# A change to a kernel

A Trainium2 kernel in Tile for eight cores. Each change is traced through the code before it is run; then its result is given, and at the end why.

## The inputs

From the reference program:

~~~python
kernel_name = 'mk_adaln_d1_jaxref_r8_4649f5'
~~~

The reference program's inputs, by name, type and shape, before any split over the cores:

~~~text
L0_attn_x: bfloat16 [4, 512, 256]
L0_attn_attn_norm_w: bfloat16 [256]
L0_attn_ffn_norm_w: bfloat16 [256]
L0_attn_w_qkv: bfloat16 [768, 256]
L0_attn_w_o: bfloat16 [256, 256]
L0_attn_w_up: bfloat16 [1024, 256]
L0_attn_w_down: bfloat16 [256, 512]
L0_ffn_Wg: bfloat16 [704, 256]
L0_ffn_Wu: bfloat16 [704, 256]
L0_ffn_Wd: bfloat16 [256, 704]
L0_ffn_Wr: bfloat16 [8, 256]
L0_ffn_Ag: bfloat16 [8, 16, 256]
L0_ffn_Bg: bfloat16 [8, 704, 16]
L0_ffn_Au: bfloat16 [8, 16, 256]
L0_ffn_Bu: bfloat16 [8, 704, 16]
L0_ffn_Ad: bfloat16 [8, 16, 704]
L0_ffn_Bd: bfloat16 [8, 256, 16]
L0_c: bfloat16 [4, 256]
L0_wmod: bfloat16 [256, 1536]
~~~

## The kernel

This version passes the check below.

~~~python
import ml_dtypes
import numpy as np
from concourse import mybir
from concourse.bass import MemoryType
BF = mybir.dt.bfloat16
F32 = mybir.dt.float32
F16 = mybir.dt.float16
ALU = mybir.AluOpType
ACT = mybir.ActivationFunctionType
AX = mybir.AxisListType
NEG = -1.0e30
EPS = 1e-5
def input_shard_spec():
    return {
        "L0_attn_x": (("core_a", "core_b"), "hbm", None),
        "L0_c": (("core_a", "core_b"), None),
    }
def _consts():
    p = np.arange(128)
    ident = np.eye(128)
    mask_qk = np.where(p[None, :] > p[:, None], NEG, 0.0)
    mask_kq = mask_qk.T
    half = (p // 4) % 2
    inv = 1.0 / 10000.0 ** ((p % 4) * 2 / 8.0)
    ang = inv[:, None] * p[None, :]
    cos = np.cos(ang)
    sin = np.sin(ang) * np.where(half == 1, 1.0, -1.0)[:, None]
    pm = ((p[:, None] // 8) % 4 == np.arange(4)[None, :]).astype(np.float64)
    iota = np.tile(np.repeat(np.arange(8.0), 16), (128, 1))
    bfc = np.concatenate([ident, mask_qk, mask_kq], 1).astype(ml_dtypes.bfloat16)
    f32c = np.concatenate([cos, sin, pm, iota], 1).astype(np.float32)
    return bfc, f32c
def kernel(tc, ins, outs):
    nc = tc.nc
    V, S, G, T = nc.vector, nc.scalar, nc.gpsimd, nc.tensor
    out = outs[0]
    bfc, f32c = _consts()
    cb_d = nc.inline_tensor(bfc, name="cbf")
    cf_d = nc.inline_tensor(f32c, name="cf32")
    with (
        tc.sbuf_pool(name="w", bufs=1) as W,
        tc.sbuf_pool(name="a", bufs=1) as A,
        tc.sbuf_pool(name="r", bufs=3) as R,
        tc.psum_pool(name="ps", bufs=2) as P,
        nc.allow_non_contiguous_dma(reason="small loads"),
    ):
        def wt(name, shape, dt=BF):
            return W.tile(shape, dt, name=name)
        def at(name, shape, dt=BF):
            return A.tile(shape, dt, name=name)
        x_sb = wt("x_sb", [128, 2, 256])
        nc.sync.dma_start(out=x_sb[:], in_=ins["L0_attn_x"][:, :, :].rearrange("o (b p) d -> p (o b) d", p=128))
        cbf = wt("cbf", [128, 384])
        nc.scalar.dma_start(out=cbf[:], in_=cb_d[:, :])
        cT = wt("cT", [128, 2])
        nc.gpsimd.dma_start(out=cT[:], in_=ins["L0_c"][:, :].rearrange("o (k p) -> p (o k)", p=128))
        nw = wt("nw", [128, 4])
        nc.gpsimd.dma_start(out=nw[:, 0:2], in_=ins["L0_attn_attn_norm_w"][:].rearrange("(k p) -> p k", p=128))
        nc.gpsimd.dma_start(out=nw[:, 2:4], in_=ins["L0_attn_ffn_norm_w"][:].rearrange("(k p) -> p k", p=128))
        wmod = wt("wmod", [128, 2, 1536])
        nc.sync.dma_start(out=wmod[:], in_=ins["L0_wmod"][:, :].rearrange("(k p) n -> p k n", p=128))
        cf = wt("cf", [128, 388], F32)
        nc.scalar.dma_start(out=cf[:], in_=cf_d[:, :])
        def load(name, key, shape, pat, **kw):
            t = wt(name, shape)
            nc.sync.dma_start(out=t[:], in_=ins[key][:, :].rearrange(pat, **kw))
            return t
        qkv_n = load("qkv_n", "L0_attn_w_qkv", [128, 6, 256], "(c p) h -> p c h", p=128)
        wo_n = load("wo_n", "L0_attn_w_o", [128, 2, 256], "(c p) h -> p c h", p=128)
        up_n = load("up_n", "L0_attn_w_up", [128, 8, 256], "(c p) h -> p c h", p=128)
        dn_n = load("dn_n", "L0_attn_w_down", [128, 2, 512], "(c p) h -> p c h", p=128)
        def load704(name, key, eng):
            t = wt(name, [128, 6, 256])
            eng.dma_start(out=t[:, 0:5, :], in_=ins[key][0:640, :].rearrange("(c p) h -> p c h", p=128))
            eng.dma_start(out=t[0:64, 5, :], in_=ins[key][640:704, :])
            return t
        wg_n = load704("wg_n", "L0_ffn_Wg", nc.sync)
        wu_n = load704("wu_n", "L0_ffn_Wu", nc.sync)
        wd_n = load("wd_n", "L0_ffn_Wd", [128, 2, 704], "(c p) h -> p c h", p=128)
        ag_n = wt("ag_n", [128, 256])
        nc.sync.dma_start(out=ag_n[:], in_=ins["L0_ffn_Ag"][:, :, :].rearrange("e r d -> (e r) d"))
        au_n = wt("au_n", [128, 256])
        nc.sync.dma_start(out=au_n[:], in_=ins["L0_ffn_Au"][:, :, :].rearrange("e r d -> (e r) d"))
        wr_n = wt("wr_n", [8, 256])
        nc.sync.dma_start(out=wr_n[:], in_=ins["L0_ffn_Wr"][:, :])
        ad_n = wt("ad_n", [128, 704])
        nc.sync.dma_start(out=ad_n[:], in_=ins["L0_ffn_Ad"][:, :, :].rearrange("e r d -> (e r) d"))
        def loadB(name, key):
            t = wt(name, [128, 6, 8, 16])
            for c in range(6):
                n = 128 if c < 5 else 64
                nc.gpsimd.dma_start(out=t[0:n, c], in_=ins[key][:, c * 128:c * 128 + n, :].rearrange("e f r -> f e r"))
            return t
        bg_n = loadB("bg_n", "L0_ffn_Bg")
        bu_n = loadB("bu_n", "L0_ffn_Bu")
        bd_n = wt("bd_n", [128, 2, 8, 16])
        for c in range(2):
            nc.gpsimd.dma_start(out=bd_n[:, c], in_=ins["L0_ffn_Bd"][:, c * 128:c * 128 + 128, :].rearrange("e f r -> f e r"))
        ident = cbf[:, 0:128]
        cosT, sinT, pm, iota = cf[:, 0:128], cf[:, 128:256], cf[:, 256:260], cf[:, 260:388]
        idh = wt("idh", [128, 128], F16)
        V.tensor_copy(idh[:], ident)
        mhalf = wt("mhalf", [128, 1], F32)
        G.memset(mhalf[:], -0.5)
        nwf = wt("nwf", [128, 4], F32)
        V.tensor_copy(nwf[:], nw[:])
        flip = [0]
        def trans(dst, srcs, scale=None, mult=None):
            n = sum(s.shape[0] for s in srcs)
            k = srcs[0].shape[1]
            pt = P.tile([128, 1024], BF, name="tp")
            o = 0
            for s in srcs:
                T.transpose(pt[0:k, o:o + s.shape[0]], s, ident[0:s.shape[0], 0:s.shape[0]])
                o += s.shape[0]
            if scale is not None:
                V.tensor_scalar(dst, pt[0:k, 0:n], scale, None, ALU.mult)
            elif mult is not None:
                V.tensor_scalar(dst, pt[0:k, 0:n], mult, None, ALU.mult)
            else:
                flip[0] ^= 1
                if flip[0]:
                    S.copy(dst, pt[0:k, 0:n])
                else:
                    V.tensor_copy(dst, pt[0:k, 0:n])
        th = at("th", [128, 2], F32)
        S.activation(th[:], cT[:], ACT.Tanh, scale=0.5)
        sc = at("sc", [128, 2], F32)
        V.tensor_scalar(sc[:], th[:], 1.0, 0.5, ALU.add, ALU.mult)
        V.tensor_tensor(sc[:], sc[:], cT[:], ALU.mult)
        shi = at("shi", [128, 2])
        V.tensor_copy(shi[:], sc[:])
        slo = at("slo", [128, 2])
        V.tensor_tensor(slo[:], sc[:], shi[:], ALU.subtract)
        shb = at("shb", [128, 4, 128])
        for k in range(2):
            V.tensor_copy(shb[:, k], shi[:, k:k + 1].to_broadcast([128, 128]))
            V.tensor_copy(shb[:, 2 + k], slo[:, k:k + 1].to_broadcast([128, 128]))
        mod = at("mod", [128, 6, 256], F32)
        for n in range(3):
            mp = P.tile([128, 512], F32, name="mm")
            for i in range(4):
                T.matmul(mp[:], lhsT=shb[:, i], rhs=wmod[:, i % 2, n * 512:n * 512 + 512], start=i == 0, stop=i == 3)
            S.copy(mod[:, 2 * n:2 * n + 2].rearrange("p a b -> p (a b)"), mp[:])
        mc = P.tile([128, 512], F32, name="mm")
        for j, n in enumerate((3, 4)):
            for kc in range(2):
                for i in range(2):
                    T.matmul(mc[:, 2 * j + kc:2 * j + kc + 1], lhsT=wmod[:, i, n * 256 + kc * 128:n * 256 + kc * 128 + 128],
                             rhs=shi[:, i:i + 1], start=i == 0, stop=i == 1)
        modc = at("modc", [128, 4], F32)
        V.tensor_copy(modc[:, 0:2], mc[:, 0:2])
        V.tensor_scalar(modc[:, 2:4], mc[:, 2:4], 1.0, None, ALU.add)
        sa, ga, gb = mod[:, 0], mod[:, 2], mod[:, 5]
        ca1 = at("ca1", [128, 256], F32)
        V.tensor_scalar(ca1[:], mod[:, 1], 1.0, None, ALU.add)
        gs = {}
        for nm, g in (("ga", ga), ("gb", gb)):
            sg = R.tile([128, 256], F32, name="sg")
            V.tensor_scalar(sg[:], g, 0.0, 2.0, ALU.is_ge, ALU.mult)
            ab = R.tile([128, 256], F32, name="ab")
            V.scalar_tensor_tensor(ab[:], g, -1.0, g, ALU.mult, ALU.max)
            V.tensor_scalar(ab[:], ab[:], 0.25, None, ALU.max)
            gt = at(nm, [128, 256], F32)
            V.scalar_tensor_tensor(gt[:], sg[:], 1.0, ab[:], ALU.subtract, ALU.mult)
            gs[nm] = gt
        def rstd(dst, var, eps):
            t = R.tile([128, 1], F32, name="ve")
            V.tensor_scalar(t[:], var, eps[0], eps[1], ALU.mult, ALU.add)
            G.tensor_tensor(dst, t[:], mhalf[:], ALU.pow)
        def lnorm(dst, src, b):
            st = R.tile([128, 6], F32, name="st")
            V.bn_stats(st[:], src)
            mv = R.tile([128, 2], F32, name="mv")
            V.bn_aggr(mv[:], st[:])
            rs = R.tile([128, 1], F32, name="rs")
            rstd(rs[:], mv[:, 1:2], (1.0, EPS))
            V.tensor_scalar(dst, src, mv[:, 0:1], rs[:], ALU.subtract, ALU.mult)
        def rms(dst, src):
            jk = R.tile([128, 256], F32, name="jk")
            ss = R.tile([128, 1], F32, name="ss")
            S.activation(jk[:], src, ACT.Square, accum_out=ss[:])
            rs = R.tile([128, 1], F32, name="rs")
            rstd(rs[:], ss[:], (1.0 / 256, EPS))
            V.tensor_scalar(dst, src, rs[:], None, ALU.mult)
        def totrans(dst, src_b):
            pt = P.tile([128, 1024], F16, name="tp")
            for kc in range(2):
                T.transpose(pt[:, kc * 128:kc * 128 + 128], src_b[:, kc * 128:kc * 128 + 128], idh[:])
            return pt
        h = at("h", [128, 2, 256], F32)
        hT = at("hT", [128, 2, 256], F16)
        for b in range(2):
            xn = R.tile([128, 256], F32, name="xn")
            lnorm(xn[:], x_sb[:, b], b)
            V.tensor_tensor(xn[:], xn[:], ca1[:], ALU.mult)
            V.tensor_tensor(h[:, b], xn[:], sa, ALU.add)
            hn = R.tile([128, 256], F16, name="hn")
            rms(hn[:], h[:, b])
            pt = totrans(None, hn)
            for kc in range(2):
                V.tensor_scalar(hT[:, kc, b * 128:b * 128 + 128], pt[:, kc * 128:kc * 128 + 128], nwf[:, kc:kc + 1], None, ALU.mult)
        qkvT = at("qkvT", [128, 2, 768])
        for kc in range(2):
            trans(qkvT[:, kc], [qkv_n[:, c, kc * 128:kc * 128 + 128] for c in range(6)])
        rotT = at("rotT", [128, 2, 512])
        for kc in range(2):
            a = qkvT[:, kc, 0:512].rearrange("p (h s d) -> p h s d", s=2, d=4)
            r = rotT[:, kc].rearrange("p (h s d) -> p h s d", s=2, d=4)
            for s in range(2):
                G.tensor_copy(r[:, :, s], a[:, :, 1 - s])
        qkT = at("qkT", [128, 4, 256], F16)
        for c in range(4):
            pa = P.tile([128, 512], F32, name="mm")
            for w, o in ((qkvT, 0), (rotT, 256)):
                for kc in range(2):
                    T.matmul(pa[:, o:o + 256], lhsT=w[:, kc, c * 128:c * 128 + 128], rhs=hT[:, kc], start=kc == 0, stop=kc == 1)
            t1 = R.tile([128, 2, 128], F32, name="t1")
            V.tensor_tensor(t1[:], pa[:, 0:256].rearrange("p (b t) -> p b t", b=2), cosT.unsqueeze(1).to_broadcast([128, 2, 128]), ALU.mult)
            t2 = R.tile([128, 2, 128], F32, name="t2")
            V.tensor_tensor(t2[:], pa[:, 256:512].rearrange("p (b t) -> p b t", b=2), sinT.unsqueeze(1).to_broadcast([128, 2, 128]), ALU.mult)
            V.tensor_tensor(qkT[:, c], t1[:].rearrange("p b t -> p (b t)"), t2[:].rearrange("p b t -> p (b t)"), ALU.add)
        v9 = at("v9", [128, 2, 32, 9], F16)
        G.memset(v9[:], 1.0)
        for b in range(2):
            pv = P.tile([128, 512], F32, name="mm")
            for kc in range(2):
                T.matmul(pv[:, 0:256], lhsT=hT[:, kc, b * 128:b * 128 + 128], rhs=qkvT[:, kc, 512:768], start=kc == 0, stop=kc == 1)
            S.copy(v9[:, b, :, 0:8], pv[:, 0:256].rearrange("p (h d) -> p h d", d=8))
        mqk = at("mqk", [128, 4, 2, 4, 128], F16)
        for c in range(4):
            for j in range(4):
                V.tensor_scalar(mqk[:, c, :, j], qkT[:, c].rearrange("p (b t) -> p b t", b=2), pm[:, j:j + 1], None, ALU.mult)
        mk4 = cbf[:, 128:256].unsqueeze(1).to_broadcast([128, 4, 128])
        mq4 = cbf[:, 256:384].unsqueeze(1).to_broadcast([128, 4, 128])
        nm = at("nm", [128, 2, 32])
        ctxT = at("ctxT", [128, 2, 256], F16)
        woT = at("woT", [128, 2, 256])
        for kc in range(2):
            trans(woT[:, kc], [wo_n[:, c, kc * 128:kc * 128 + 128] for c in range(2)])
        upT = at("upT", [128, 2, 1024])
        for kc in range(2):
            trans(upT[:, kc], [up_n[:, c, kc * 128:kc * 128 + 128] for c in range(8)])
        dnT = at("dnT", [128, 4, 256])
        trans(dnT[:].rearrange("p a b -> p (a b)"), [dn_n[:, o, f * 128:f * 128 + 128] for f in range(4) for o in range(2)])
        x2 = at("x2", [128, 2, 256], F32)
        x2T = at("x2T", [128, 2, 256], F16)
        for b in range(2):
            ts = slice(b * 128, b * 128 + 128)
            pT = R.tile([128, 32, 128], F16, name="pT", bufs=2)
            for c in range(2):
                for g2 in range(2):
                    s1 = P.tile([128, 2, 512], F32, name="s")
                    for gi in range(2):
                        g = g2 * 2 + gi
                        ps = slice(32 * g, 32 * g + 32)
                        T.matmul(s1[:, gi], lhsT=ident, rhs=mk4, start=True, stop=False)
                        T.matmul(s1[:, gi], lhsT=qkT[ps, c, ts], rhs=mqk[ps, 2 + c, b], start=False, stop=True)
                    h0 = c * 16 + g2 * 8
                    V.tensor_reduce(nm[:, b, h0:h0 + 8], s1[:].rearrange("p a (j k) -> p (a j) k", k=128), AX.X, ALU.max, negate=True)
            for c in range(2):
                for g2 in range(2):
                    s2 = P.tile([128, 2, 512], F32, name="s")
                    for gi in range(2):
                        g = g2 * 2 + gi
                        ps = slice(32 * g, 32 * g + 32)
                        T.matmul(s2[:, gi], lhsT=ident, rhs=mq4, start=True, stop=False)
                        for j in range(4):
                            hh = c * 16 + g * 4 + j
                            T.matmul(s2[:, gi, j * 128:j * 128 + 128], lhsT=nm[:, b, hh:hh + 1].to_broadcast([128, 128]), rhs=ident, start=False, stop=False)
                        T.matmul(s2[:, gi], lhsT=qkT[ps, 2 + c, ts], rhs=mqk[ps, c, b], start=False, stop=True)
                    h0 = c * 16 + g2 * 8
                    S.activation(pT[:, h0:h0 + 8].rearrange("p a k -> p (a k)"), s2[:].rearrange("p a k -> p (a k)"), ACT.Exp, scale=8 ** -0.5)
            cx = P.tile([128, 512], F32, name="mm")
            for hh in range(32):
                T.matmul(cx[:, hh * 9:hh * 9 + 9], lhsT=pT[:, hh], rhs=v9[:, b, hh], start=True, stop=True)
            cx3 = cx[:, 0:288].rearrange("p (h d) -> p h d", d=9)
            rc = R.tile([128, 32, 1], F32, name="rc")
            V.reciprocal(rc[:], cx3[:, :, 8:9])
            cn = R.tile([128, 256], F16, name="cn")
            V.tensor_tensor(cn[:].rearrange("p (h d) -> p h d", d=8), cx3[:, :, 0:8], rc[:].to_broadcast([128, 32, 8]), ALU.mult)
            pt = totrans(None, cn)
            V.tensor_copy(ctxT[:, :, ts], pt[:, 0:256].rearrange("p (k t) -> p k t", k=2))
            po = P.tile([128, 512], F32, name="mm")
            for kc in range(2):
                T.matmul(po[:, 0:256], lhsT=ctxT[:, kc, ts], rhs=woT[:, kc], start=kc == 0, stop=kc == 1)
            V.tensor_tensor(x2[:, b], h[:, b], po[:, 0:256], ALU.add)
            hn = R.tile([128, 256], F16, name="hn")
            rms(hn[:], x2[:, b])
            pt = totrans(None, hn)
            for kc in range(2):
                V.tensor_scalar(x2T[:, kc, ts], pt[:, kc * 128:kc * 128 + 128], nwf[:, 2 + kc:3 + kc], None, ALU.mult)
        gT = at("gT", [128, 2, 704])
        uT = at("uT", [128, 2, 704])
        for dst, src in ((gT, wg_n), (uT, wu_n)):
            for kc in range(2):
                trans(dst[:, kc], [src[0:(128 if c < 5 else 64), c, kc * 128:kc * 128 + 128] for c in range(6)])
        arT = at("arT", [128, 2, 264])
        for kc in range(2):
            ks = slice(kc * 128, kc * 128 + 128)
            trans(arT[:, kc], [ag_n[:, ks], au_n[:, ks], wr_n[:, ks]])
        bgT = at("bgT", [128, 704])
        buT = at("buT", [128, 704])
        for dst, src in ((bgT, bg_n), (buT, bu_n)):
            trans(dst[:], [src[0:(128 if c < 5 else 64), c].rearrange("p e r -> p (e r)") for c in range(6)], mult=2.0)
        wdT = at("wdT", [128, 6, 256])
        trans(wdT[:, 0:4].rearrange("p a b -> p (a b)"), [wd_n[:, o, f * 128:f * 128 + 128] for f in range(4) for o in range(2)])
        trans(wdT[:, 4], [wd_n[:, o, 512:640] for o in range(2)])
        trans(wdT[0:64, 5], [wd_n[:, o, 640:704] for o in range(2)])
        adT = at("adT", [128, 6, 128])
        trans(adT[:, 0:5].rearrange("p a b -> p (a b)"), [ad_n[:, f * 128:f * 128 + 128] for f in range(5)])
        trans(adT[0:64, 5], [ad_n[:, 640:704]])
        bdT = at("bdT", [128, 256])
        trans(bdT[:], [bd_n[:, c].rearrange("p e r -> p (e r)") for c in range(2)], mult=2.0)
        aT = at("aT", [128, 4, 256], F16)
        for f in range(4):
            pg = P.tile([128, 512], F32, name="mm")
            for o, fo in ((0, f), (256, 4 + f)):
                for kc in range(2):
                    T.matmul(pg[:, o:o + 256], lhsT=upT[:, kc, fo * 128:fo * 128 + 128], rhs=x2T[:, kc], start=kc == 0, stop=kc == 1)
            sg = R.tile([128, 256], F32, name="slu")
            S.activation(sg[:], pg[:, 0:256], ACT.Silu)
            V.scalar_tensor_tensor(aT[:, f], sg[:], 2.0 ** -6, pg[:, 256:512], ALU.mult, ALU.mult)
        x3 = at("x3", [128, 2, 256], F32)
        h2T = at("h2T", [128, 2, 256], F16)
        lg = at("lg", [128, 2, 8], F32)
        oh = at("oh", [128, 2, 2, 128])
        ow = at("ow", [128, 2, 2, 128])
        for b in range(2):
            ts = slice(b * 128, b * 128 + 128)
            pd = P.tile([128, 512], F32, name="mm")
            for f in range(4):
                T.matmul(pd[:, 0:256], lhsT=aT[:, f, ts], rhs=dnT[:, f], start=f == 0, stop=f == 3)
            t = R.tile([128, 256], F32, name="t3")
            V.scalar_tensor_tensor(t[:], pd[:, 0:256], 64.0, x2[:, b], ALU.mult, ALU.add)
            V.tensor_tensor(t[:], t[:], gs["ga"][:], ALU.mult)
            V.tensor_tensor(x3[:, b], t[:], x_sb[:, b], ALU.add)
            hn = R.tile([128, 256], F16, name="hn")
            lnorm(hn[:], x3[:, b], b)
            pt = totrans(None, hn)
            for kc in range(2):
                V.tensor_scalar(h2T[:, kc, ts], pt[:, kc * 128:kc * 128 + 128], modc[:, 2 + kc:3 + kc], modc[:, kc:kc + 1], ALU.mult, ALU.add)
            pl = P.tile([128, 512], F32, name="mm")
            for kc in range(2):
                T.matmul(pl[:, 0:8], lhsT=h2T[:, kc, ts], rhs=arT[:, kc, 256:264], start=kc == 0, stop=kc == 1)
            V.tensor_copy(lg[:, b], pl[:, 0:8])
            m8 = R.tile([128, 8], F32, name="m8")
            V.max(m8[:], lg[:, b])
            ix = R.tile([128, 8], mybir.dt.uint32, name="ix")
            V.max_index(ix[:], m8[:], lg[:, b])
            ixf = R.tile([128, 8], F32, name="ixf")
            V.tensor_copy(ixf[:], ix[:])
            for k in range(2):
                V.tensor_scalar(oh[:, b, k], iota, ixf[:, k:k + 1], None, ALU.is_equal)
            d8 = R.tile([128, 8], F32, name="d8")
            V.tensor_scalar(d8[:], m8[:], m8[:, 0:1], None, ALU.subtract)
            t8 = R.tile([128, 8], F32, name="t8")
            S.activation(t8[:], d8[:], ACT.Tanh, scale=0.5)
            u8 = R.tile([128, 8], F32, name="u8")
            V.tensor_scalar(u8[:], t8[:], -1.0, 1.0, ALU.mult, ALU.add)
            V.reciprocal(u8[:], u8[:])
            e8 = R.tile([128, 8], F32, name="e8")
            V.scalar_tensor_tensor(e8[:], t8[:], 1.0, u8[:], ALU.add, ALU.mult)
            sm = R.tile([128, 1], F32, name="sm")
            V.tensor_reduce(sm[:], e8[:], AX.X, ALU.add)
            V.reciprocal(sm[:], sm[:])
            V.tensor_scalar(e8[:, 0:2], e8[:, 0:2], sm[:], None, ALU.mult)
            for k in range(2):
                V.tensor_scalar(ow[:, b, k], iota, ixf[:, k:k + 1], e8[:, k:k + 1], ALU.is_equal, ALU.mult)
        zT = at("zT", [128, 2, 256])
        pz = P.tile([128, 512], F32, name="mm")
        for i in range(2):
            for kc in range(2):
                T.matmul(pz[:, i * 256:i * 256 + 256], lhsT=arT[:, kc, i * 128:i * 128 + 128], rhs=h2T[:, kc], start=kc == 0, stop=kc == 1)
        S.copy(zT[:].rearrange("p a b -> p (a b)"), pz[:])
        mw = at("mw", [128, 2, 256])
        zm = at("zm", [128, 2, 2, 256])
        for src, wh in ((oh, 0), (ow, 1)):
            pm2 = P.tile([128, 512], F32, name="mm")
            for b in range(2):
                for k in range(2):
                    T.matmul(pm2[:, k * 256 + b * 128:k * 256 + b * 128 + 128], lhsT=src[:, b, k], rhs=ident, start=True, stop=True)
            if wh:
                S.copy(mw[:].rearrange("p a b -> p (a b)"), pm2[:])
            else:
                for i in range(2):
                    V.tensor_tensor(zm[:, i], pm2[:].rearrange("p (k t) -> p k t", k=2), zT[:, i].unsqueeze(1).to_broadcast([128, 2, 256]), ALU.mult)
        hb = at("hb", [128, 6, 256])
        hs = at("hs", [128, 6, 512])
        for f in range(6):
            n = 128 if f < 5 else 64
            fs = slice(f * 128, f * 128 + n)
            pb = P.tile([128, 512], F32, name="mm")
            for i, w in enumerate((gT, uT)):
                for kc in range(2):
                    T.matmul(pb[0:n, i * 256:i * 256 + 256], lhsT=w[:, kc, fs], rhs=h2T[:, kc], start=kc == 0, stop=kc == 1)
            sg = R.tile([128, 256], F32, name="slu")
            S.activation(sg[0:n], pb[0:n, 0:256], ACT.Silu)
            V.tensor_tensor(hb[0:n, f], sg[0:n], pb[0:n, 256:512], ALU.mult)
            pk = P.tile([128, 2, 512], F32, name="s")
            for i, (w, lb) in enumerate(((gT, bgT), (uT, buT))):
                for kc in range(2):
                    T.matmul(pk[0:n, i], lhsT=w[:, kc, fs], rhs=h2T[:, kc].unsqueeze(1).to_broadcast([128, 2, 256]), start=kc == 0, stop=False)
                T.matmul(pk[0:n, i], lhsT=lb[:, fs], rhs=zm[:, i].rearrange("p k t -> p (k t)"), start=False, stop=True)
            sk = R.tile([128, 512], F32, name="slk")
            S.activation(sk[0:n], pk[0:n, 0], ACT.Silu)
            V.tensor_tensor(hs[0:n, f], sk[0:n], pk[0:n, 1], ALU.mult)
        pzd = P.tile([128, 512], F32, name="mm")
        for f in range(6):
            n = 128 if f < 5 else 64
            T.matmul(pzd[:], lhsT=adT[0:n, f], rhs=hs[0:n, f], start=f == 0, stop=f == 5)
        zd = at("zd", [128, 2, 256])
        V.tensor_tensor(zd[:].rearrange("p a b -> p (a b)"), pzd[:], mw[:].rearrange("p a b -> p (a b)"), ALU.mult)
        mine = at("mine", [128, 2, 256])
        every = at("every", [128, 8, 512])
        for b in range(2):
            ts = slice(b * 128, b * 128 + 128)
            pf = P.tile([128, 512], F32, name="mm")
            for f in range(6):
                n = 128 if f < 5 else 64
                T.matmul(pf[:, 0:256], lhsT=hb[0:n, f, ts], rhs=wdT[0:n, f], start=f == 0, stop=False)
            for k in range(2):
                T.matmul(pf[:, 0:256], lhsT=zd[:, k, ts], rhs=bdT[:], start=False, stop=k == 1)
            t = R.tile([128, 256], F32, name="t3")
            V.tensor_tensor(t[:], pf[:, 0:256], gs["gb"][:], ALU.mult)
            V.tensor_tensor(mine[:, b], t[:], x3[:, b], ALU.add)
        with tc.collective(replica_groups=[list(range(8))], shared_outs=[every[:]], sems=1) as cc:
            (recv,) = cc.sems
            cc.remote_dma_broadcast_einops(every[:], mine[:].rearrange("p a b -> p (a b)"), remote_sem=recv, repeat="R p f -> S p R f")
            cc.wait_inc(recv, 16, acquire=[every[:]])
        nc.sync.dma_start(out=out[:, :, :].rearrange("b (h k p) d -> p (b h) k d", h=2, k=2), in_=every[:].rearrange("p r (k d) -> p r k d", k=2))
~~~

## The check

Each version is built for the chip and then run in the instruction-level simulator with its race detector on. The run must end, and the outputs must be finite and agree with the reference within bounds. A version can fail by a data race, a semaphore race, a deadlock, NaN or inf, wrong values, a read of memory that it has not written, or a refusal by the build. The simulator fills memory that was never written with NaN and refuses most reads of bytes that still belong to an earlier tile. Tile gives a tile its slot at its first write; tiles of one tag take their slots in the order in which the code first writes them, while other ready work may be reordered; a deadlock over slots is found when the kernel is built.

## Change 1, to the kernel above

~~~diff
--- before.py
+++ after.py
@@ -18,8 +18,10 @@
 def _consts():
     p = np.arange(128)
     ident = np.eye(128)
-    mask_qk = np.where(p[None, :] > p[:, None], NEG, 0.0)
-    mask_kq = mask_qk.T
+    p32 = np.arange(32)
+    tri = np.where(p32[None, :] > (p % 32)[:, None], NEG, 0.0)
+    i32 = (p32[None, :] == (p % 32)[:, None]) * 1.0
+    ones = np.ones((128, 128))
     half = (p // 4) % 2
     inv = 1.0 / 10000.0 ** ((p % 4) * 2 / 8.0)
     ang = inv[:, None] * p[None, :]
@@ -27,7 +29,7 @@
     sin = np.sin(ang) * np.where(half == 1, 1.0, -1.0)[:, None]
     pm = ((p[:, None] // 8) % 4 == np.arange(4)[None, :]).astype(np.float64)
     iota = np.tile(np.repeat(np.arange(8.0), 16), (128, 1))
-    bfc = np.concatenate([ident, mask_qk, mask_kq], 1).astype(ml_dtypes.bfloat16)
+    bfc = np.concatenate([ident, tri, i32, ones], 1).astype(ml_dtypes.bfloat16)
     f32c = np.concatenate([cos, sin, pm, iota], 1).astype(np.float32)
     return bfc, f32c
 def kernel(tc, ins, outs):
@@ -50,7 +52,7 @@
             return A.tile(shape, dt, name=name)
         x_sb = wt("x_sb", [128, 2, 256])
         nc.sync.dma_start(out=x_sb[:], in_=ins["L0_attn_x"][:, :, :].rearrange("o (b p) d -> p (o b) d", p=128))
-        cbf = wt("cbf", [128, 384])
+        cbf = wt("cbf", [128, 320])
         nc.scalar.dma_start(out=cbf[:], in_=cb_d[:, :])
         cT = wt("cT", [128, 2])
         nc.gpsimd.dma_start(out=cT[:], in_=ins["L0_c"][:, :].rearrange("o (k p) -> p (o k)", p=128))
@@ -231,9 +233,9 @@
         for c in range(4):
             for j in range(4):
                 V.tensor_scalar(mqk[:, c, :, j], qkT[:, c].rearrange("p (b t) -> p b t", b=2), pm[:, j:j + 1], None, ALU.mult)
-        mk4 = cbf[:, 128:256].unsqueeze(1).to_broadcast([128, 4, 128])
-        mq4 = cbf[:, 256:384].unsqueeze(1).to_broadcast([128, 4, 128])
-        nm = at("nm", [128, 2, 32])
+        tri, i32, ones = cbf[:, 128:160], cbf[:, 160:192], cbf[:, 192:320]
+        nm = at("nm", [128, 2, 2, 4, 4])
+        dg = at("dg", [128, 2, 8, 4, 32])
         ctxT = at("ctxT", [128, 2, 256], F16)
         woT = at("woT", [128, 2, 256])
         for kc in range(2):
@@ -245,32 +247,48 @@
         trans(dnT[:].rearrange("p a b -> p (a b)"), [dn_n[:, o, f * 128:f * 128 + 128] for f in range(4) for o in range(2)])
         x2 = at("x2", [128, 2, 256], F32)
         x2T = at("x2T", [128, 2, 256], F16)
+        GR = [slice(32 * g, 32 * g + 32) for g in range(4)]
+        for b in range(2):
+            def pass1(dst, c, ch):
+                n = 32 * ch + 32
+                for ps in GR:
+                    T.matmul(dst[ps], lhsT=qkT[ps, c, b * 128 + 32 * ch:b * 128 + 32 * ch + 32], rhs=mqk[ps, 2 + c, b, :, 0:n], start=True, stop=False, skip_group_check=True)
+                d4 = dst.rearrange("p (j k) -> p j k", j=4)
+                for ps in GR:
+                    T.matmul(d4[ps, :, n - 32:n], lhsT=ident[ps, ps], rhs=tri[ps].unsqueeze(1).to_broadcast([32, 4, 32]), start=False, stop=True, skip_group_check=True)
+            def rmax(src, ch, k):
+                V.tensor_reduce(nm[:, b, :, :, ch], src.rearrange("p c (j k) -> p c j k", k=k), AX.X, ALU.max, negate=True)
+            x0 = P.tile([128, 2, 512], F32, name="s", bufs=2)
+            for c in range(2):
+                pass1(x0[:, c], c, 3)
+            rmax(x0[:], 3, 128)
+            x1 = P.tile([128, 2, 512], F32, name="s", bufs=2)
+            for c in range(2):
+                pass1(x1[:, c, 0:384], c, 2)
+                pass1(x1[:, c, 384:512], c, 0)
+            rmax(x1[:, :, 0:384], 2, 96)
+            rmax(x1[:, :, 384:512], 0, 32)
+            x2_ = P.tile([128, 2, 512], F32, name="s", bufs=2)
+            for c in range(2):
+                pass1(x2_[:, 0, 256 * c:256 * c + 256], c, 1)
+            rmax(x2_[:, 0].rearrange("p (c n) -> p c n", c=2), 1, 64)
+            V.tensor_tensor(dg[:, b].rearrange("p a h q -> p (a h) q"), nm[:, b].rearrange("p c j h -> p (c j h)").unsqueeze(2).to_broadcast([128, 32, 32]),
+                            i32.unsqueeze(1).to_broadcast([128, 32, 32]), ALU.mult)
         for b in range(2):
             ts = slice(b * 128, b * 128 + 128)
             pT = R.tile([128, 32, 128], F16, name="pT", bufs=2)
             for c in range(2):
                 for g2 in range(2):
-                    s1 = P.tile([128, 2, 512], F32, name="s")
+                    s2 = P.tile([128, 2, 512], F32, name="s", bufs=2)
                     for gi in range(2):
-                        g = g2 * 2 + gi
-                        ps = slice(32 * g, 32 * g + 32)
-                        T.matmul(s1[:, gi], lhsT=ident, rhs=mk4, start=True, stop=False)
-                        T.matmul(s1[:, gi], lhsT=qkT[ps, c, ts], rhs=mqk[ps, 2 + c, b], start=False, stop=True)
-                    h0 = c * 16 + g2 * 8
-                    V.tensor_reduce(nm[:, b, h0:h0 + 8], s1[:].rearrange("p a (j k) -> p (a j) k", k=128), AX.X, ALU.max, negate=True)
-            for c in range(2):
-                for g2 in range(2):
-                    s2 = P.tile([128, 2, 512], F32, name="s")
+                        ps = GR[g2 * 2 + gi]
+                        T.matmul(s2[:, gi], lhsT=ones[ps], rhs=dg[ps, b, 4 * c:4 * c + 4].rearrange("p j h q -> p (j h q)"), start=True, stop=False)
                     for gi in range(2):
-                        g = g2 * 2 + gi
-                        ps = slice(32 * g, 32 * g + 32)
-                        T.matmul(s2[:, gi], lhsT=ident, rhs=mq4, start=True, stop=False)
-                        for j in range(4):
-                            hh = c * 16 + g * 4 + j
-                            T.matmul(s2[:, gi, j * 128:j * 128 + 128], lhsT=nm[:, b, hh:hh + 1].to_broadcast([128, 128]), rhs=ident, start=False, stop=False)
+                        ps = GR[g2 * 2 + gi]
                         T.matmul(s2[:, gi], lhsT=qkT[ps, 2 + c, ts], rhs=mqk[ps, c, b], start=False, stop=True)
                     h0 = c * 16 + g2 * 8
                     S.activation(pT[:, h0:h0 + 8].rearrange("p a k -> p (a k)"), s2[:].rearrange("p a k -> p (a k)"), ACT.Exp, scale=8 ** -0.5)
+                    G.affine_select(pT[:, h0:h0 + 8], pT[:, h0:h0 + 8], pattern=[[0, 8], [1, 128]], compare_op=ALU.is_ge, fill=0.0, base=0, channel_multiplier=-1)
             cx = P.tile([128, 512], F32, name="mm")
             for hh in range(32):
                 T.matmul(cx[:, hh * 9:hh * 9 + 9], lhsT=pT[:, hh], rhs=v9[:, b, hh], start=True, stop=True)
@@ -397,7 +415,7 @@
             sg = R.tile([128, 256], F32, name="slu")
             S.activation(sg[0:n], pb[0:n, 0:256], ACT.Silu)
             V.tensor_tensor(hb[0:n, f], sg[0:n], pb[0:n, 256:512], ALU.mult)
-            pk = P.tile([128, 2, 512], F32, name="s")
+            pk = P.tile([128, 2, 512], F32, name="s", bufs=2)
             for i, (w, lb) in enumerate(((gT, bgT), (uT, buT))):
                 for kc in range(2):
                     T.matmul(pk[0:n, i], lhsT=w[:, kc, fs], rhs=h2T[:, kc].unsqueeze(1).to_broadcast([128, 2, 256]), start=kc == 0, stop=False)
~~~

### Trace

1. Hunks in order.
 - `_consts`: the two 128-wide masks go; `tri` [128,32], `i32` [128,32] and `ones` [128,128] come in.
 - `cbf` shrinks from 384 to 320 columns.
 - `mk4`/`mq4` go. `nm` becomes [128,2,2,4,4], and `dg` [128,2,8,4,32] bf16 is new.
 - A separate loop over `b` computes the row maxima: `x0`, `x1`, `x2_` on tag "s", 32x32 matmuls, four reduces, then one multiply into `dg`.
 - The main loop loses `s1` and the mask matmul. Its offset matmul becomes `ones[ps]` times `dg`, and `G.affine_select` on `pT` follows the Exp.
 - `pk` and the other "s" tiles say `bufs=2`.

2. Constants. 128+32+32+128 = 320, the width of `cbf`. The views 0:128, 128:160, 160:192 and 192:320 match the concatenation order. Later code reads only `ident` from the old layout, and its place is unchanged.

3. Space. "tp" takes 2 banks, "mm" 2, and "s" 2 tiles of 4 KiB = 4 banks: 8 of 8, as the pool default of 2 already gave. `dg` adds 2·8·4·32·2 = 4096 bytes per partition; `nm` stays at 64 elements and `cbf` loses 128 bytes. Growth is small.

4. `pass1`, first trip: b=0, c=0, ch=3, n=128. For g=0, `lhsT=qkT[0:32, 0, 96:128]` is K=32, M=32; `rhs=mqk[0:32, 2, 0, :, 0:128]` is [32,4,128]; the output is partitions 0:32, 512 fp32, one bank. For g=3 the operands start at 96 and the output at 96, so the tile position is (96,96). Both are multiples of 32. Output partition 32g+q is query 96+q for heads of group g.
 Middle trip: ch=2, n=96 gives 384 columns in 0:384. Then ch=0, n=32 gives 128 columns in 384:512 of the same bank. Last trip: ch=1, n=64 gives 256 columns at 256·c in bank 0 of `x2_`.

5. Does one `start=True` wipe another open group? The Trainium skill's PSUM page has the first matmul clear bits over the bank times the quadrants written. In one `pass1` the four starts go to four different quadrants. In `x1` the ch=2 group receives its `tri` matmul before the ch=0 start is issued, and matmuls complete in program order. Cleared bits on a finished group leave its data intact. `x2_` with c=0 then c=1 is the same. No partial sum is lost.

6. Do the four row tiles collide in a bank? They write one bank at nearly the same time, each into its own 32-partition quadrant. The PSUM page reports the collision between row tiles as measured within one bank and quadrant, but it also quotes a vendor sentence that forbids different row tiles in one bank at once. The diagonal placement here keeps quadrants disjoint, so the measured condition is not met. A small doubt remains because of the quoted sentence.

7. The diagonal mask. `lhsT=ident[ps, ps]` with `tri[ps]` broadcast to [32,4,32] adds tri[q,k'] at columns n-32+k', which is key 32ch+k' for query 32ch+q. It masks k'>q, and keys past n are never computed. The maximum is therefore over causal keys only.

8. Reduces. `x0` with k=128, `x1[:, :, 0:384]` with k=96, `x1[:, :, 384:512]` with k=32, `x2_[:, 0]` with k=64: each gives [128,2,4] into `nm[:, b, :, :, ch]`. ch = 3, 2, 0, 1 covers all four, so `dg` reads no unwritten bytes. Bank 1 of `x2_` is neither written nor read.

9. `dg`. Row (g,q') holds nm[c,j,h] where q equals q', else 0. `ones[ps]` summed over the 32 rows gives, for every key partition, nm for head c·16+g·4+j and query 32h+q. The 512 columns run j, h, q, which is j then query, the layout of `mqk[ps, c, b]`. The first matmul of each bank has `start=True`, and the second is the same row tile into the same bank; gi=0 and gi=1 use different banks. Heads and columns agree.

10. Slots of tag "s": `x0`, `x1`, `x2_` for both b, then eight `s2`, then six `pk`. Each is released by its reduces, Exp or product, and no tile waits on a later one. No cycle appears.

11. `affine_select` on Pool works on `pT` in SBUF, so PSUM is not touched by it. The value is base − key + query ≥ 0, with head step 0: entries with query ≥ key are kept, the rest become 0. The `cx` matmuls read `pT` after it through the tile dependency. Logic and direction are right.

12. What does Exp now see above the diagonal? Before, `mq4` put −1e30 there, so Exp gave 0. Now the entry is (score − causal max)·8^-0.5 with no mask. For query 0 the maximum is the score against key 0 alone, so 127 other keys per head are bounded by nothing. `pT` is `F16`, whose largest value is 65504, so an exponent above about 11.1 becomes inf, and one above about 88 overflows fp32 as well.

13. Are scores that large? The input draw is not printed. The code gives evidence: `V.scalar_tensor_tensor(aT[:, f], sg[:], 2.0 ** -6, ...)` scales a product of projected activations to keep it in `F16`, undone by 64.0 later. Such scaling would cost precision if projections of normalised rows were well below 1. The passing kernel also paid for a full extra score pass to subtract the maximum. Both point to projections well above 1, and score differences of tens or more after the 0.35 factor. With 2·32 first-query rows alone, a difference above 11 is then near certain.

14. Does the fill undo it? A select replaces inf by 0, so `cx`, `rc` and the output would stay finite: the denominator takes only causal entries, one of which is near 1. The inf is nonetheless written to `pT` by the Exp before Pool reads it. The Trainium skill does not say that the F16 conversion saturates. Whether an intermediate inf is refused is not settled by the printed lines.

15. Weighing. Indices, groups, slots, space and masks close. The surviving fault is the unmasked Exp: inf in `pT` on the first b, independent of schedule, if scores are large as the scaling suggests. The row-tile bank question ranks lower. The forecast is inf on the way, with a pass close behind should only outputs be tested or scores be modest.

Verdict before the run: it produces NaN or inf (chance of passing: 46 in 100).

### Result

The version produced NaN or inf.

~~~text
concourse.bass_interp.WorkerFailure: Worker process crashed during simulation: 1 (exit code 1), 2 (exit code 1), 3 (exit code 1), 4 (exit code 1), 5 (exit code 1), 6 (exit code 1), 7 (exit code 1), 8 (exit code 1)
Worker 1 raised bass_rust.NonfiniteError: dt.float32@s_562_set:[[1024, 128], [1, 1024]]_acted has 81 nonfinite elements, 0.061798095703125%
(The other workers' errors are in this exception's `raised`, and on stderr.)
~~~

## Trying a fix

Step 12 found this: the 81 nonfinite values, 0.0618% of 128 x 1024 `dt.float32` elements, fit the unmasked Exp over `s2`, overflowing before the F16 write. The repair must bound its input; a minimum in PSUM spares the dropped mask matmul.

~~~diff
--- before.py
+++ after.py
@@ -287,4 +287,5 @@
                         ps = GR[g2 * 2 + gi]
                         T.matmul(s2[:, gi], lhsT=qkT[ps, 2 + c, ts], rhs=mqk[ps, c, b], start=False, stop=True)
+                        V.tensor_scalar(s2[:, gi], s2[:, gi], 30.0, None, ALU.min)
                     h0 = c * 16 + g2 * 8
                     S.activation(pT[:, h0:h0 + 8].rearrange("p a k -> p (a k)"), s2[:].rearrange("p a k -> p (a k)"), ACT.Exp, scale=8 ** -0.5)
~~~

At 30 the exponent is 10.6 and Exp about 40,000, under 65504, so both fp32 and F16 stay finite. Causal entries lie near or below 0 up to the bf16 rounding of `nm`, so the minimum leaves them alone, and `affine_select` zeroes the rest. No tile or bank is added. The remaining risks are the in-place fp32 PSUM write and the row tiles of `pass1` sharing a bank; both weigh little. Chance of passing: 85 in 100.

The patched version passed the check.

The pass bears out the unbounded Exp input as the fault: with each bank of `s2` held to 30 nothing non-finite is left. It does not measure how far causal scores stay below 30, and the patched version was not run on a chip. The patch keeps the intermediate finite and so quiets the check: `G.affine_select` still does the masking, and it already replaced the same entries by 0 in the unpatched version. It gives up a direct step from matmul to Exp: 16 Vector instructions come between. A −1e30 mask added to `s2` before the Exp should also serve.

## Why change 1 failed

Where an activation's result must be finite, as in this check, an Exp needs an upper bound on every entry it reads, not only on those kept afterwards. Subtracting `nm` bounds the causal entries alone, since `nm` is a maximum over causal keys, as it already was through `mk4`. In the first kernel `T.matmul(s2[:, gi], lhsT=ident, rhs=mq4, start=True, stop=False)` protected the others: it put −1e30 there before the Exp. That a non-finite intermediate is refused comes from the message.

On a chip only the checker objects: `fill=0.0` replaces each such entry before `cx` reads `pT`, though no run shows it (not run).

The trace in hindsight. The forecast was right, and by the right cause. Step 12 decided it: "Now the entry is (score − causal max)·8^-0.5 with no mask".

Step 13 rested on a guess about undisclosed inputs, taken from the `2.0 ** -6` scaling; the result bears it out more strongly, since the fp32 value overflowed, beyond F16's limit of about 11.1 on the exponent. Step 15's "inf in `pT` on the first b" is unproved: the message names the fp32 result and no b. Step 14's open doubt is settled: the intermediate is refused.

Step 6's doubt over row tiles sharing a bank stays in the patched version, whose `pass1` is unchanged; that pass settles nothing for a chip.

To carry over. When a causal mask moves from before an Exp to after it, and the subtracted maximum covers only the unmasked keys, check how large the masked scores can get: a later select hides the overflow from the output but not from a check on the Exp's result.
